# Overlapping the last neighbour sum of the first layer with the start of that layer's dense work, with the ring slots rotated and the layer-0 evacuation reordered

A Trainium2 kernel in raw Bass, reviewed for correctness before it was run.

## The reference

~~~python
import numpy as np
import jax
import jax.numpy as jnp
def _softmax(x, axis=-1):
    return jax.nn.softmax(x, axis=axis)
def _gelu(x):
    return jax.nn.gelu(x, approximate=True)
def _silu(x):
    return jax.nn.silu(x)
def _sigmoid(x):
    return jax.nn.sigmoid(x)
def _layernorm(x, axis=-1, eps=1e-05):
    m = jnp.mean(x, axis=axis, keepdims=True)
    v = jnp.var(x, axis=axis, keepdims=True)
    return (x - m) / jnp.sqrt(v + eps)
def _scatter_add(tgt, idx, src, axis=0):
    return tgt.at[idx].add(src)
def _segment_sum(src, seg, n):
    return jax.ops.segment_sum(src, seg, n)
kernel_name = 'mk_gnn_resnorm_d4_gnn_r32_fb7b30'
def setup_inputs(seed: int=0):
    np.random.seed(seed)
    _w = jnp.asarray
    def _rec_inputs():
        import jax
        import jax.numpy as jnp
        _gk = jax.random.key(seed)
        x = -0.000202 + 1 * jax.random.normal(jax.random.fold_in(_gk, 1), (3125, 128), jnp.float32)
        _s = jax.random.randint(jax.random.fold_in(_gk, 2), (50000,), 0, 3125, jnp.int32)
        _d = jax.random.randint(jax.random.fold_in(_gk, 3), (50000,), 0, 3125, jnp.int32)
        _loop = jnp.arange(3125, dtype=jnp.int32)
        src = jnp.concatenate([_s, _d, _loop])
        dst = jnp.concatenate([_d, _s, _loop])
        _o = jnp.argsort(dst, stable=True)
        src = src[_o]
        dst = dst[_o]
        edge_attr_6 = 0.00011001 + 1.00018 * jax.random.normal(jax.random.fold_in(_gk, 12), (103125, 6), jnp.float32)
        edge_weight = jax.random.uniform(jax.random.fold_in(_gk, 15), (103125,), jnp.float32, 0.0, 0.999998)
        return (x, src, dst, edge_attr_6, edge_weight)
    x, src, dst, edge_attr_6, edge_weight = _rec_inputs()
    def _L0_gnn_setup():
        import jax, jax.numpy as jnp
        import numpy as np
        N_NODES = 50000
        N_EDGES = 25000
        D_IN = 128
        D_OUT = 128
        key = jax.random.key(seed)
        ks = jax.random.split(key, 8)
        x = jax.random.normal(ks[0], (N_NODES, D_IN), dtype=jnp.float32)
        edge_index = jax.random.randint(ks[1], (2, N_EDGES), 0, N_NODES, dtype=jnp.int64)
        s = 1.0 / np.sqrt(D_IN)
        so = 1.0 / np.sqrt(D_OUT)
        W1 = jax.random.uniform(ks[2], (D_IN, D_OUT), jnp.float32, -s, s)
        b1 = jax.random.uniform(ks[3], (D_OUT,), jnp.float32, -s, s)
        W2 = jax.random.uniform(ks[4], (D_OUT, D_OUT), jnp.float32, -so, so)
        b2 = jax.random.uniform(ks[5], (D_OUT,), jnp.float32, -so, so)
        Wres = jax.random.uniform(ks[6], (D_IN, D_OUT), jnp.float32, -s, s)
        bres = jax.random.uniform(ks[7], (D_OUT,), jnp.float32, -s, s)
        return {'x': x, 'edge_index': edge_index, 'W1': W1, 'b1': b1, 'W2': W2, 'b2': b2, 'Wres': Wres, 'bres': bres}
    _L0_gnn_all = _L0_gnn_setup()
    _L0_gnn_in = {k: v for k, v in _L0_gnn_all.items() if k in ('W1', 'b1', 'W2', 'b2', 'Wres', 'bres')}
    del _L0_gnn_all
    def _L1_gnn_setup():
        import jax, jax.numpy as jnp
        import numpy as np
        N_NODES = 3125
        N_EDGES = 50000
        D = 128
        def mean_agg(x, src, dst, n):
            s = jax.ops.segment_sum(x[src], dst, num_segments=n)
            deg = jax.ops.segment_sum(jnp.ones(src.shape[0], x.dtype), dst, num_segments=n)
            return s / jnp.maximum(deg, 1.0)[:, None]
        def gin_layer(x, Wa, ba, Wb, bb):
            h = x @ Wa.T + ba
            h = h @ Wb.T + bb
            return jax.nn.relu(h)
        key = jax.random.key(seed)
        ks = jax.random.split(key, 8)
        sc = 1.0 / np.sqrt(D)
        return {'features': jax.random.normal(ks[0], (N_NODES, D), jnp.float32), 'src': jax.random.randint(ks[1], (N_EDGES,), 0, N_NODES, jnp.int32), 'dst': jax.random.randint(ks[2], (N_EDGES,), 0, N_NODES, jnp.int32), 'W1a': jax.random.normal(ks[3], (D, D), jnp.float32) * sc, 'b1a': jnp.zeros((D,), jnp.float32), 'W1b': jax.random.normal(ks[4], (D, D), jnp.float32) * sc, 'b1b': jnp.zeros((D,), jnp.float32), 'W2a': jax.random.normal(ks[5], (D, D), jnp.float32) * sc, 'b2a': jnp.zeros((D,), jnp.float32), 'W2b': jax.random.normal(ks[6], (D, D), jnp.float32) * sc, 'b2b': jnp.zeros((D,), jnp.float32)}
    _L1_gnn_all = _L1_gnn_setup()
    _L1_gnn_in = {k: v for k, v in _L1_gnn_all.items() if k in ('W1a', 'b1a', 'W1b', 'b1b', 'W2a', 'b2a', 'W2b', 'b2b')}
    del _L1_gnn_all
    def _L2_gnn_setup():
        import jax, jax.numpy as jnp
        import numpy as np
        N, D, E = (50000, 128, 25000)
        NUM_ITERS = 4
        EPS = 0.1
        GAMMA = 0.1
        key = jax.random.key(seed)
        k1, k2, k3, k4, k5, k6 = jax.random.split(key, 6)
        x = jax.random.normal(k1, (N, D), dtype=jnp.float32)
        edge_index = jax.random.randint(k2, (2, E), 0, N, dtype=jnp.int64)
        edge_weight = jax.random.uniform(k3, (E,), dtype=jnp.float32)
        W = jax.random.normal(k4, (D, D), dtype=jnp.float32) * 0.05
        bias = jax.random.normal(k5, (D,), dtype=jnp.float32) * 0.05
        W_phi = jax.random.normal(k6, (D, D), dtype=jnp.float32) * 0.05
        return {'x': x, 'edge_index': edge_index, 'edge_weight': edge_weight, 'W': W, 'bias': bias, 'W_phi': W_phi}
    _L2_gnn_all = _L2_gnn_setup()
    _L2_gnn_in = {k: v for k, v in _L2_gnn_all.items() if k in ('W', 'bias', 'W_phi')}
    del _L2_gnn_all
    def _L3_gnn_setup():
        import jax, jax.numpy as jnp
        import numpy as np
        N_NODES = 50000
        N_EDGES = 25000
        IN_F = 128
        OUT_F = 128
        EDGE_F = 6
        key = jax.random.key(seed)
        k1, k2, k3, k4, k5, k6, k7 = jax.random.split(key, 7)
        nodeFeatures = jax.random.normal(k1, (N_NODES, IN_F), dtype=jnp.float32)
        edgeIndex = jax.random.randint(k2, (N_EDGES, 2), 0, N_NODES, dtype=jnp.int64)
        edgeFeatures = jax.random.normal(k3, (N_EDGES, EDGE_F), dtype=jnp.float32)
        lim_n = 1.0 / np.sqrt(IN_F)
        lim_e = 1.0 / np.sqrt(EDGE_F)
        W = jax.random.uniform(k4, (IN_F, OUT_F), minval=-lim_n, maxval=lim_n, dtype=jnp.float32)
        b = jax.random.uniform(k5, (OUT_F,), minval=-lim_n, maxval=lim_n, dtype=jnp.float32)
        We = jax.random.uniform(k6, (EDGE_F, OUT_F), minval=-lim_e, maxval=lim_e, dtype=jnp.float32)
        be = jax.random.uniform(k7, (OUT_F,), minval=-lim_e, maxval=lim_e, dtype=jnp.float32)
        return {'nodeFeatures': nodeFeatures, 'edgeIndex': edgeIndex, 'edgeFeatures': edgeFeatures, 'W': W, 'b': b, 'We': We, 'be': be}
    _L3_gnn_all = _L3_gnn_setup()
    _L3_gnn_in = {k: v for k, v in _L3_gnn_all.items() if k in ('W', 'b', 'We', 'be')}
    del _L3_gnn_all
    return {'x': x, 'src': src, 'dst': dst, 'edge_attr_6': edge_attr_6, 'edge_weight': edge_weight, 'L0_gnn_W1': _L0_gnn_in['W1'], 'L0_gnn_b1': _L0_gnn_in['b1'], 'L0_gnn_W2': _L0_gnn_in['W2'], 'L0_gnn_b2': _L0_gnn_in['b2'], 'L0_gnn_Wres': _L0_gnn_in['Wres'], 'L0_gnn_bres': _L0_gnn_in['bres'], 'L1_gnn_W1a': _L1_gnn_in['W1a'], 'L1_gnn_b1a': _L1_gnn_in['b1a'], 'L1_gnn_W1b': _L1_gnn_in['W1b'], 'L1_gnn_b1b': _L1_gnn_in['b1b'], 'L1_gnn_W2a': _L1_gnn_in['W2a'], 'L1_gnn_b2a': _L1_gnn_in['b2a'], 'L1_gnn_W2b': _L1_gnn_in['W2b'], 'L1_gnn_b2b': _L1_gnn_in['b2b'], 'L2_gnn_W': _L2_gnn_in['W'], 'L2_gnn_bias': _L2_gnn_in['bias'], 'L2_gnn_W_phi': _L2_gnn_in['W_phi'], 'L3_gnn_W': _L3_gnn_in['W'], 'L3_gnn_b': _L3_gnn_in['b'], 'L3_gnn_We': _L3_gnn_in['We'], 'L3_gnn_be': _L3_gnn_in['be']}
def reference(x, src, dst, edge_attr_6, edge_weight, L0_gnn_W1, L0_gnn_b1, L0_gnn_W2, L0_gnn_b2, L0_gnn_Wres, L0_gnn_bres, L1_gnn_W1a, L1_gnn_b1a, L1_gnn_W1b, L1_gnn_b1b, L1_gnn_W2a, L1_gnn_b2a, L1_gnn_W2b, L1_gnn_b2b, L2_gnn_W, L2_gnn_bias, L2_gnn_W_phi, L3_gnn_W, L3_gnn_b, L3_gnn_We, L3_gnn_be):
    import jax
    import jax.numpy as jnp
    def _L0_gnn_ref(x, edge_index, W1, b1, W2, b2, Wres, bres):
        import jax, jax.numpy as jnp
        import numpy as np
        N_NODES = 50000
        N_EDGES = 25000
        D_IN = 128
        D_OUT = 128
        src = edge_index[0]
        dst = edge_index[1]
        agg = jax.ops.segment_sum(x[src], dst, num_segments=x.shape[0])
        h = x + agg
        h = jnp.maximum(h @ W1 + b1, 0.0) @ W2 + b2
        res = x @ Wres + bres
        return res + h
    def _L1_gnn_ref(features, src, dst, W1a, b1a, W1b, b1b, W2a, b2a, W2b, b2b):
        import jax, jax.numpy as jnp
        import numpy as np
        N_NODES = 3125
        N_EDGES = 50000
        D = 128
        def mean_agg(x, src, dst, n):
            s = jax.ops.segment_sum(x[src], dst, num_segments=n)
            deg = jax.ops.segment_sum(jnp.ones(src.shape[0], x.dtype), dst, num_segments=n)
            return s / jnp.maximum(deg, 1.0)[:, None]
        def gin_layer(x, Wa, ba, Wb, bb):
            h = x @ Wa.T + ba
            h = h @ Wb.T + bb
            return jax.nn.relu(h)
        n = features.shape[0]
        h = features + mean_agg(features, src, dst, n)
        h = gin_layer(h, W1a, b1a, W1b, b1b)
        h = jax.nn.relu(h)
        h2 = h + mean_agg(h, src, dst, n)
        out = gin_layer(h2, W2a, b2a, W2b, b2b)
        return out
    def _L2_gnn_ref(x, edge_index, edge_weight, W, bias, W_phi):
        import jax, jax.numpy as jnp
        import numpy as np
        N, D, E = (50000, 128, 25000)
        NUM_ITERS = 4
        EPS = 0.1
        GAMMA = 0.1
        n, d = x.shape
        src, dst = (edge_index[0], edge_index[1])
        A = W - W.T - GAMMA * jnp.eye(d, dtype=W.dtype)
        deg = jnp.zeros((n,), dtype=x.dtype).at[dst].add(edge_weight) + 1.0
        dinv = jax.lax.rsqrt(deg)
        norm = dinv[src] * dinv[dst] * edge_weight
        self_norm = dinv * dinv
        def step(xc, _):
            h = xc @ W_phi.T
            neigh = jnp.zeros_like(h).at[dst].add(norm[:, None] * h[src])
            neigh = neigh + self_norm[:, None] * h
            conv = xc @ A.T + neigh + bias
            return (xc + EPS * jnp.tanh(conv), None)
        out, _ = jax.lax.scan(step, x, None, length=NUM_ITERS)
        return out
    def _L3_gnn_ref(nodeFeatures, edgeIndex, edgeFeatures, W, b, We, be):
        import jax, jax.numpy as jnp
        import numpy as np
        N_NODES = 50000
        N_EDGES = 25000
        IN_F = 128
        OUT_F = 128
        EDGE_F = 6
        transformed = nodeFeatures @ W + b
        edgeMsg = edgeFeatures @ We + be
        src = edgeIndex[:, 0]
        dst = edgeIndex[:, 1]
        messages = transformed[src] + edgeMsg
        aggregated = jax.ops.segment_sum(messages, dst, num_segments=nodeFeatures.shape[0])
        return jax.nn.relu(aggregated)
    edge_index = jnp.stack([src, dst])
    edge_index_t = jnp.stack([src, dst], axis=1)
    x = _layernorm(x + _L0_gnn_ref(x, edge_index, L0_gnn_W1, L0_gnn_b1, L0_gnn_W2, L0_gnn_b2, L0_gnn_Wres, L0_gnn_bres), axis=-1)
    x = _layernorm(x + _L1_gnn_ref(x, src, dst, L1_gnn_W1a, L1_gnn_b1a, L1_gnn_W1b, L1_gnn_b1b, L1_gnn_W2a, L1_gnn_b2a, L1_gnn_W2b, L1_gnn_b2b), axis=-1)
    x = _layernorm(x + _L2_gnn_ref(x, edge_index, edge_weight, L2_gnn_W, L2_gnn_bias, L2_gnn_W_phi), axis=-1)
    x = _layernorm(x + _L3_gnn_ref(x, edge_index_t, edge_attr_6, L3_gnn_W, L3_gnn_b, L3_gnn_We, L3_gnn_be), axis=-1)
    return x
_drawn_inputs = setup_inputs
def setup_inputs(seed=0):
    import zlib
    import numpy as np
    out = dict(_drawn_inputs(seed))
    spreads = {'L1_gnn_b1a': (0.0, 0.1),
     'L1_gnn_b1b': (0.0, 0.1),
     'L1_gnn_b2a': (0.0, 0.1),
     'L1_gnn_b2b': (0.0, 0.1)}
    factors = {'edge_weight': 8.0, 'L0_gnn_b1': 4.302, 'L2_gnn_bias': 6.26}
    for name, (base, spread) in spreads.items():
        noise = np.random.default_rng([zlib.crc32(name.encode()), seed]).standard_normal(out[name].shape)
        drawn = base * np.exp(spread * noise) if base else spread * noise
        out[name] = jnp.asarray(drawn.astype(out[name].dtype))
    for name, factor in factors.items():
        out[name] = (out[name] * factor).astype(out[name].dtype)
    return out
~~~

## The kernel before

This version passed the check below.

Parts that the change does not touch are left out, as marked.

~~~python
from contextlib import ExitStack
import concourse.bass as bass
from concourse import mybir
F32 = mybir.dt.float32
F16 = mybir.dt.float16
BF16 = mybir.dt.bfloat16
I32 = mybir.dt.int32
U32 = mybir.dt.uint32
ALU = mybir.AluOpType
ACT = mybir.ActivationFunctionType
AX = mybir.AxisListType.X
NODES = 3125
EDGES = 103125
D = 128
NP = 125
NC = NODES // NP
SLOTS = 64
PAIRS = (NC + 1) // 2
BT4 = 5
BLOCK = 256
WIN = BT4 * BLOCK
NBLK = BT4 * -(-(EDGES + SLOTS) // WIN)
FIND = 8
FINDS = -(-NC // FIND)
EP = NBLK * BLOCK
FE = 8
BATCH = 128 // FE
LO = NC + 1
UNITS = 15
SLOTS3 = 3
UNIT_AT = tuple(25 * (u // 3) + (0, 9, 17)[u % 3] for u in range(UNITS)) + (NP,)
UNITS_TO = (4, 8, 12, UNITS)
STEP_AT = tuple(UNIT_AT[u] for u in (0,) + UNITS_TO)
STEPS = len(STEP_AT) - 1
HALF_AT = STEP_AT[::2]
SUM_BANK = 7
GRP = 4
GROUP_AT = (0, 4, 8, 12, 16, 20, 23, NC)
GROUPS = len(GROUP_AT) - 1
GCOL = GRP * NP
REC_AT = (0, 3, 6, 11, 16, 21, NC)
RECS = len(REC_AT) - 1
KCH = 5
W_KS = ((0, 12), (12, NC))
ROUNDS = 8
S8_REST = FE * (NC - BATCH)
EPS_LN = 1e-5
GAMMA = 0.1
EPS_STEP = 0.1
WEIGHT_MAX = 1000.0
X_MAX = 60.0
X_SCALE = 1024.0
L1_MAX = 1.0
TILES = EP // 128
ORDERED = -(-EDGES // 128)
ROUND_MAGIC = 1.5 * 2 ** 23
def chunks_of(g):
    return GROUP_AT[g + 1] - GROUP_AT[g]
def groups_to(k):
    return sum(a < k for a in GROUP_AT[:-1])
def recs_to(k):
    return sum(a < k for a in REC_AT[:-1])
def layer_of(r):
    return [0, 1, 1, 2, 2, 2, 2, 3][r]
def build_program(nc, x, edge_pairs, edge_w, dst_blocks, edge_feats, w, out):
    ctx = ExitStack()
    with ctx:
        def sb(name, shape, dt=F32):
            return ctx.enter_context(nc.sbuf_tensor(name, shape, dt))
        def sem(name):
            return ctx.enter_context(nc.semaphore(name))
        count_mats = nc.dram_tensor("count_mats", (PAIRS, 2, 128, NC * NP), F16).ap()
        weight_mats = nc.dram_tensor("weight_mats", (PAIRS, 2, 128, NC * NP), F32).ap()
        inv_row = nc.dram_tensor("inv_row", (NC, NP), F32).ap()
        table = nc.dram_tensor("edge_table", (EP, 3), F32).ap()
        ps = ctx.enter_context(nc.psum_tensor("ps", [128, 8, 512], F32))
# ... lines 77 to 81 left out
        XT = sb("XT", [D, NODES])
# ... lines 83 to 93 left out
        WT = {k: sb("sbT_" + k, [D, D]) for k in ("L1_W1b", "L1_W2b", "L2_W", "L2_Wphi")}
        RAW = ("L1_W1a", "L1_W2a") + tuple(WT)
# ... lines 96 to 115 left out
        ARENA = 155520
        arena = sb("arena", [128, ARENA // 4])
        def at(off, parts, shape, dt=F32):
            size = 4 if dt in (F32, I32, U32) else 2
            n = 1
# ... lines 121 to 147 left out
        REC_MAX = max(z - a for a, z in zip(REC_AT, REC_AT[1:]))
# ... lines 149 to 153 left out
        STG_C = NC * 2 * NP
# ... lines 155 to 157 left out
        STEP_MAX = max(z - a for a, z in zip(STEP_AT, STEP_AT[1:]))
        hot_hi = [at(75000 + 8704 * i, 128, [STEP_MAX, 128], F16) for i in range(2)]
        HALF_MAX = max(z - a for a, z in zip(HALF_AT, HALF_AT[1:]))
# ... lines 161 to 171 left out
        RING = 4
# ... lines 173 to 177 left out
        Y = [at(108000 + 2048 * i, NP, [GRP, D]) for i in range(2)]
        Z = [at(112096 + 2048 * i, NP, [GRP, D]) for i in range(2)]
# ... lines 180 to 195 left out
        h_dram = nc.dram_tensor("h_rows", (NODES, D), F32).ap()
        def parts(r):
            return parts_odd if r % 2 else parts_even
        def rows32(r):
# ... lines 200 to 250 left out
        mats_out = sem("mats_out")
        agg0_done = sem("agg0_done")
        sum0_out = sem("sum0_out")
        rep_ps = sem("rep_ps")
        rep_ok = sem("rep_ok")
# ... lines 256 to 268 left out
        g_stored = sem("g_stored")
        slot_in = [sem(f"slot_in{i}") for i in range(RING)]
        item_used = sem("item_used")
        t1_ready = sem("t1_ready")
        s1_done = sem("s1_done")
        t2_ready = sem("t2_ready")
        s2_done = sem("s2_done")
        s2_read = sem("s2_read")
        pre_tanh = sem("pre_tanh")
        tanh_ok = sem("tanh_ok")
        var_ready = sem("var_ready")
        std_ready = sem("std_ready")
        v_ready = sem("v_ready")
        scale_ready = sem("scale_ready")
        hi_ok = sem("hi_ok")
        parts_ready = sem("parts_ready")
        s3_done = sem("s3_done")
        xt_ready = sem("xt_ready")
        y_ready = sem("y_ready")
        y_out = [sem(f"y_out{i}") for i in range(2)]
        items = [(r, g, m) for r in range(1, ROUNDS) for g in range(GROUPS)
                 for m in ((0, 1) if layer_of(r) == 2 else (0,))]
        item_no = {it: i for i, it in enumerate(items)}
        SUMS_PAD = 8
        OUT_PAD = 4
        def by_mode(eng, fast, general):
            eng.wait_ge(mode_ok, 1)
# ... lines 296 to 302 left out
        def _(sp):
# ... lines 304 to 314 left out
            for a, z in ((0, 112), (112, NP)):
                sp.dma_start(Xn[a:z, :, :], rows[a:z]).then_inc(x_in, 16)
            for i, k in enumerate(("L0_b1", "L1_b1a", "L1_b2a")):
                sp.dma_start(bcol[:, i:i + 1], w[k].rearrange("(d o) -> d o", o=1),
# ... lines 319 to 338 left out
            def fast_loads():
                sp.sem_inc(stg_free, 2)
                sp.wait_ge(deg_ok, 1)
                sp.dma_start(inv_row.rearrange("c t -> t c"), inv_n[:, :],
                             allow_slow_non_contiguous=True).then_inc(inv_out, 16)
                with sp.Fori(0, PAIRS) as q:
                    sp.wait_ge(counts_out, UNITS * q + UNITS)
                    sp.dma_start(count_mats[bass.ds(q, 1)].rearrange("a j p n -> p (a j) n"),
# ... lines 347 to 351 left out
                                 .rearrange("p a (j n) -> p (a j) n", j=2)).then_inc(mats_out, 16)
                    sp.wait_ge(mats_out, 32 * q + 32)
                    sp.sem_inc(stg_free, 1)
                sp.wait_ge(inv_out, 16)
                sp.wait_ge(hots_ok, STEPS * PAIRS)
                row = inv_row.rearrange("c t -> (c t)").rearrange("(o n) -> o n", o=1)
                full = GROUPS - 2
                sp.dma_start(inv_deg[:, 0:full, 0:GCOL],
                             row[:, 0:full * GCOL].rearrange("o (g n) -> o g n", n=GCOL).to_broadcast([D, full, GCOL])).then_inc(inv_in, 16)
                for g in range(full, GROUPS):
                    a, z = NP * GROUP_AT[g], NP * GROUP_AT[g + 1]
                    sp.dma_start(inv_deg[:, g, 0:z - a], row[:, a:z].to_broadcast([D, z - a])).then_inc(inv_in, 16)
                sp.wait_ge(sum0_out, PAIRS + 1)
                for i, (r, g, m) in enumerate(items):
                    n, cs = chunks_of(g), slice(GROUP_AT[g], GROUP_AT[g + 1])
                    if i >= RING:
                        over_w = r == 7 and i - item_no[(7, 0, 0)] < RING and i % 2 == 0
                        sp.wait_ge(item_used, i - RING + (2 if over_w else 1))
                    if layer_of(r) == 2:
                        a, z = (NP * k for k in W_KS[m])
                        sp.dma_start(ring_w[i % RING][:, 0:n, :, :].rearrange("p c k n -> p c (k n)"),
                                     weight_mats.rearrange("a j p n -> (a j) p n")[cs, :, a:z].rearrange("c p n -> p c n")).then_inc(slot_in[i % RING], 16)
                    else:
                        sp.dma_start(ring_c[i % RING][:, 0:n, :, :].rearrange("p c k n -> p c (k n)"),
                                     count_mats.rearrange("a j p n -> (a j) p n")[cs].rearrange("c p n -> p c n")).then_inc(slot_in[i % RING], 16)
                stores()
            by_mode(sp, fast_loads, general)
        @block.gpsimd
        def _(pool):
            nc.gpsimd.iota(node_no, [[NC, 128]], base=-(NODES // 2), channel_multiplier=0,
                           allow_small_or_imprecise_dtypes=True)
            nc.gpsimd.memset(blk_ones, 1.0).then_inc(node_no_ok, 1)
            nc.gpsimd.memset(ident[:, :], 0.0)
            nc.gpsimd.memset(eps_col[:, :], EPS_LN)
            nc.gpsimd.memset(one_col[:, :], 1.0)
            nc.gpsimd.iota(dval[:, :], [[1, FINDS * FIND]], base=0, channel_multiplier=NC,
# ... lines 388 to 442 left out
        def _(dve):
# ... lines 444 to 474 left out
            for i in range(FINDS):
# ... lines 476 to 479 left out
                v.tensor_scalar(ptr3[:, cs], ptrf[:, cs], 3.0, None, ALU.mult)
                v.tensor_scalar(ptr8[:, cs], ptrf[:, cs], float(FE), None, ALU.mult).then_inc(ptr_ok, 1)
            dve.wait_ge(order_in, 32)
            link(v.tensor_tensor(after, after, here, ALU.subtract))
# ... lines 484 to 595 left out
            def split(r, g, n, src, general):
                if general:
                    if r and g == 0:
                        dve.wait_ge(g_stored, 16 * r)
                    v.tensor_copy(g_rows[:, GROUP_AT[g]:GROUP_AT[g] + n, :], src).then_inc(parts_ready, 1)
                    dve.wait_ge(parts_ready, GROUPS * r + g + 1)
                    return
                to = parts(r + 1)
                cs = slice(GROUP_AT[g], GROUP_AT[g] + n)
                link(v.tensor_copy(to[:, 0, cs, :], src))
                v.tensor_tensor(to[:, 1, cs, :], src, to[:, 0, cs, :], ALU.subtract).then_inc(parts_ready, 1)
            def scaled(r, g, n, src, z, scale, general):
                if general:
                    link(v.tensor_tensor(z, src, scale, ALU.mult))
                    split(r, g, n, z, True)
                else:
                    v.tensor_tensor(rows32(r + 1)[:, GROUP_AT[g]:GROUP_AT[g] + n, :], src, scale, ALU.mult).then_inc(parts_ready, 1)
            def first_sum(q, general):
                r, g = divmod(q, GROUPS)
# ... lines 615 to 647 left out
            def finish(q, general):
# ... lines 649 to 658 left out
                if r == 0:
                    v.tensor_tensor(y, pc, bias(0), ALU.add).then_inc(s2_read, 1)
                    dve.wait_ge(s2_read, q + 1)
                    layer_norm(xn, y, i, n).then_inc(v_ready, 1)
                    dve.wait_ge(v_ready, q + 1)
                    split(r, g, n, xn, general)
                elif r == 1:
# ... lines 666 to 668 left out
                    dve.wait_ge(s2_read, q + 1)
                    v.tensor_scalar(y, y, 0.0, None, ALU.max).then_inc(v_ready, 1)
                    dve.wait_ge(v_ready, q + 1)
                    split(r, g, n, y, general)
                elif r == 2:
# ... lines 674 to 676 left out
                    link(v.scalar_tensor_tensor(y, y, 0.0, xn, ALU.max, ALU.add))
                    layer_norm(xn, y, i, n).then_inc(v_ready, 1)
                    dve.wait_ge(v_ready, q + 1)
                    v.tensor_copy(Cn[:, cs, :], xn)
                    scaled(r, g, n, xn, z, scale, general)
                elif layer_of(r) == 2:
# ... lines 683 to 688 left out
                    if r < 6:
                        v.scalar_tensor_tensor(cn, z, EPS_STEP, cn, ALU.mult, ALU.add).then_inc(v_ready, 1)
                        dve.wait_ge(v_ready, q + 1)
                        scaled(r, g, n, cn, z, scale, general)
                    else:
                        link(v.scalar_tensor_tensor(cn, z, EPS_STEP, cn, ALU.mult, ALU.add))
                        link(v.tensor_tensor(y, cn, xn, ALU.add))
                        layer_norm(xn, y, i, n).then_inc(v_ready, 1)
                        dve.wait_ge(v_ready, q + 1)
                        split(r, g, n, xn, general)
                else:
# ... lines 700 to 704 left out
            def moments_0(g):
                i, n = g % 2, chunks_of(g)
                y = Y[i][:, 0:n, :]
                pc = ps[0:NP, 4 + i, :].rearrange("p (c f) -> p c f", f=D)[:, 0:n, :]
# ... lines 709 to 714 left out
                for c in range(n):
                    ins = v.bn_aggr(mv[:, i, c, :], stats[:, i, c, :])
                ins.then_inc(var_ready, 1)
                lns[0] += 1
            def scales_0(g):
                i, n = g % 2, chunks_of(g)
                dve.wait_ge(std_ready, g + 1)
                link(v.reciprocal(rstd[:, i, 0:n], std[:, i, 0:n]))
                v.scalar_tensor_tensor(shift[:, i, 0:n], mv[:, i, 0:n, 0], -1.0, rstd[:, i, 0:n],
                                       ALU.mult, ALU.mult).then_inc(scale_ready, 1)
            def rest_0(g):
                cs = slice(GROUP_AT[g], GROUP_AT[g + 1])
                dve.wait_ge(hi_ok, g + 1)
                v.tensor_tensor(parts(1)[:, 1, cs, :], Xn[:, cs, :], parts(1)[:, 0, cs, :], ALU.subtract).then_inc(parts_ready, 1)
                dve.sem_inc(t1_ready, 1)
            def attributes(c):
                buf = attrs[c % 3][0:NP]
                link(v.tensor_scalar(slot_used, slot_no, S8[:, c, 0:1], None, ALU.is_lt))
                dve.wait_ge(attrs_in[c % 3], 16 * (c // 3 + 1))
                link(v.tensor_tensor(buf, buf, slot_used.unsqueeze(2).to_broadcast([NP, SLOTS, FE]), ALU.mult))
                v.tensor_reduce(S8[:, c, 2:FE], buf[:, :, 2:FE].rearrange("p s f -> p f s"), AX, ALU.add).then_inc(attrs_ok, 1)
            def spread_w8():
                v.tensor_tensor(W8_by_chunk, W8_rep[:, :].unsqueeze(1).to_broadcast([128, BATCH, D]),
                                own_chunk[:, :].unsqueeze(2).to_broadcast([128, BATCH, D]), ALU.mult).then_inc(w8_ok, 1)
            def fast():
# ... lines 740 to 743 left out
                dve.wait_ge(col_ok, 16)
                with dve.Fori(1, PAIRS) as q:
                    for half in range(2):
                        produce(q, half)
# ... lines 748 to 756 left out
                for q in range(GROUPS, ROUNDS * GROUPS):
                    first_sum(q, False)
                    finish(q, False)
                    if layer_of(q // GROUPS) == 2 and q - 3 * GROUPS < NC:
                        attributes(q - 3 * GROUPS)
                        if q - 3 * GROUPS == NC - 1:
# ... lines 763 to 810 left out
        def _(act):
            s = nc.scalar
            act.wait_ge(table_out, 16)
            for k, t in Wn.items():
                act.dma_start(t[:, :], w[k]).then_inc(w_in, 16)
            for i, k in enumerate(RAW):
                act.dma_start(raw_w[:, i, :], w[k]).then_inc(w_in, 16)
            for i, k in enumerate(("L0_b2", "L0_bres", "L1_b1b", "L1_b2b", "L2_bias")):
                act.dma_start(brow[:, i, :], w[k].rearrange("(o d) -> o d", o=1).to_broadcast([128, D])).then_inc(w_in, 16)
            for g in range(GROUPS):
                n = chunks_of(g) * NP
                act.wait_ge(xt_ps, g + 1)
                s.activation(XT[:, NP * GROUP_AT[g]:NP * GROUP_AT[g] + n], ps[:, 6 + g % 2, 0:n], ACT.Copy).then_inc(xt0_ok, 1)
            act.wait_ge(x_in, 32)
            s.activation(parts_even[:, 0], Xn[:, :, :], ACT.Copy, scale=X_SCALE).then_inc(round_ok, 1)
            def record_columns(b):
                g, k = divmod(b, 4)
                n = min(4, PAIRS - 4 * g)
                act.wait_ge(col_ps, b + 1 if g < 3 else 16)
                src = record_bank(b, n).rearrange("p (q t) -> p q t", t=NP).unsqueeze(3).to_broadcast([128, n, NP, 2])
                if k == 1:
# ... lines 832 to 838 left out
            for i, k in enumerate(WT):
                if k != "L2_W":
                    act.wait_ge(wt_ps, len(WT))
                    s.activation(WT[k][:, :], ps[:, 4, i * D:i * D + D], ACT.Copy).then_inc(wt_copied, 1)
            for b in range(4, 8):
                record_columns(b)
            act.wait_ge(fold_ps, 1)
            s.activation(L1_W[0][:, :], ps[:, 5, 0:D], ACT.Copy)
            s.activation(L1_W[1][:, :], ps[:, 5, D:2 * D], ACT.Copy).then_inc(fold_copied, 1)
            for b in range(8, 16):
                record_columns(b)
            act.wait_ge(deg_ok, 1)
            s.activation(degr[:, :], degr[:, :], ACT.Sqrt).then_inc(sq_ok, 1)
            def relu_bias(q):
                r, g = divmod(q, GROUPS)
                n = chunks_of(g) * NP
                act.wait_ge(s1_done, q + 1)
                if q >= 2:
                    act.wait_ge(s2_done, q - 1)
                s.activation(T2[q % 2][:, 0:n], ps[:, 2 + q % 2, 0:n], ACT.Relu,
                             bias=bcol[:, 0:1]).then_inc(t2_ready, 1)
            def columns(q):
                r, g = divmod(q, GROUPS)
                n = chunks_of(g) * NP
                act.wait_ge(s3_done, q + 1)
                s.activation(XT[:, NP * GROUP_AT[g]:NP * GROUP_AT[g] + n], ps[:, 6 + q % 2, 0:n], ACT.Copy).then_inc(xt_ready, 1)
            def fast():
                def sums_of(u, weight):
# ... lines 867 to 869 left out
                def leave(q, odd, u):
                    cols = slice(UNIT_AT[u], UNIT_AT[u + 1])
                    act.wait_ge(sums_ok, UNITS * q + u + 1 + SUMS_PAD)
                    s.activation(stg_c[odd].rearrange("p j k t -> p k j t")[:, :, :, cols], sums_of(u, 0),
                                 ACT.Copy).then_inc(counts_out, 1)
                    s.activation(stg_w[odd].rearrange("p j k t -> p k j t")[:, :, :, cols], sums_of(u, 1),
                                 ACT.Copy).then_inc(weights_out, 1)
                def sum_out(q):
                    act.wait_ge(agg0_done, q + 3)
                    s.activation(sum0[:, bass.ds(q * (2 * NP), 2 * NP)], ps[:, SUM_BANK, 0:2 * NP], ACT.Copy,
                                 scale=1.0 / X_SCALE).then_inc(sum0_out, 1)
                def pair(q, odd, first=False):
                    act.wait_ge(stg_free, q + 1)
                    act.wait_ge(agg0_done, q + 1)
                    for u in range(UNITS):
                        leave(q, odd, u)
                    if not first:
                        sum_out(q - 1)
                act.sem_inc(sum0_out, 1)
                pair(0, 0, first=True)
                with act.Fori(1, PAIRS, 2) as q:
                    pair(q, 1)
                    pair(q + 1, 0)
                sum_out(PAIRS - 1)
                after_build(False)
            def general():
                act.wait_ge(deg_ok, 2)
                s.activation(degr[:, :], degr[:, :], ACT.Sqrt).then_inc(sq_ok, 1)
                after_build(True)
            def after_build(general):
                def take_degrees(g):
                    n = chunks_of(g) * NP
                    act.wait_ge(rep_ps, g + 1)
                    s.activation(inv_deg[:, g, 0:n], ps[:, g % 2, 0:n], ACT.Copy).then_inc(rep_ok, 1)
                if general:
                    for g in range(GROUPS):
                        take_degrees(g)
                lns = [0]
                if not general:
                    relu_bias(0)
                    for g in range(GROUPS):
                        i, n, cs = g % 2, chunks_of(g), slice(GROUP_AT[g], GROUP_AT[g + 1])
                        if g + 1 < GROUPS:
                            relu_bias(g + 1)
                        act.wait_ge(var_ready, g + 1)
                        s.activation(std[:, i, 0:n], mv[:, i, 0:n, 1], ACT.Sqrt, bias=eps_col[0:NP, :]).then_inc(std_ready, 1)
                        if g:
                            columns(g - 1)
                        act.wait_ge(scale_ready, g + 1)
                        for c in range(n):
                            ins = s.activation(Xn[:, GROUP_AT[g] + c, :], Y[i][:, c, :], ACT.Identity,
                                               bias=shift[:, i, c:c + 1], scale=rstd[:, i, c:c + 1])
                        ins.then_inc(v_ready, 1)
                        act.wait_ge(v_ready, g + 1)
                        s.activation(parts(1)[:, 0, cs, :], Xn[:, cs, :], ACT.Copy).then_inc(hi_ok, 1)
                    lns[0] = GROUPS
                for q in range(0 if general else GROUPS, ROUNDS * GROUPS):
                    r, g = divmod(q, GROUPS)
                    i, n = q % 2, chunks_of(g)
                    if r == 0:
                        relu_bias(q)
                    if r == 7 and g == 0:
                        act.wait_ge(s8_ps, 1)
                        s.activation(S8T[:, 0, :], ps[:, 3, 0:NP], ACT.Copy)
                        s.activation(S8T[0:S8_REST, 1, :], ps[0:S8_REST, 3, NP:2 * NP], ACT.Copy).then_inc(s8_ok, 1)
                    if not general and 1 <= q and (q - 1) // GROUPS < 7:
                        columns(q - 1)
                    if layer_of(r) == 2:
                        act.wait_ge(pre_tanh, q - 3 * GROUPS + 1)
                        s.activation(Z[i][:, 0:n, :], Y[i][:, 0:n, :], ACT.Tanh).then_inc(tanh_ok, 1)
                    if r in (0, 2, 6, 7):
                        lns[0] += 1
                        act.wait_ge(var_ready, lns[0])
                        s.activation(std[:, i, 0:n], mv[:, i, 0:n, 1], ACT.Sqrt, bias=eps_col[0:NP, :]).then_inc(std_ready, 1)
                    if general and r < 6:
                        columns(q)
            by_mode(act, fast, general)
        @block.tensor
        def _(pe):
# ... lines 949 to 991 left out
            t.matmul(ps[:, SUM_BANK, 0:D], eights[:, :], W8[:, :], start=True, stop=True).then_inc(w8_ps, 1)
            for b in range(8, 16):
                record_rows(b)
            def product1(q, general=False):
                r, g = divmod(q, GROUPS)
                n = chunks_of(g)
                bank = 2 + q % 2
                if r == 0:
                    if q >= 2:
                        pe.wait_ge(t2_ready, q - 1)
                    if general:
                        pe.wait_ge(t1_ready, q + 1)
                    rhs = T1[q % 2][:, 0:n * NP] if general else sum0[:, NP * GROUP_AT[g]:NP * GROUP_AT[g] + n * NP]
                    t.matmul(ps[:, bank, 0:n * NP], Wn["L0_W1"][:, :], rhs, start=True, stop=True).then_inc(s1_done, 1)
                    return
                if layer_of(r) == 1:
                    return
                if q - 2 < 3 * GROUPS:
                    pe.wait_ge(t2_ready, GROUPS)
                elif q - 2 < 7 * GROUPS:
                    pe.wait_ge(s2_read, q - 1)
                if layer_of(r) == 2:
                    pe.wait_ge(t1_ready, q + 1)
                    for c in range(n):
                        ins = t.matmul(ps[0:NP, bank, c * D:c * D + D], T1[q % 2][:, c * NP:c * NP + NP],
                                       WT["L2_Wphi"][:, :], start=True, stop=True)
                    ins.then_inc(s1_done, 1)
                elif g == 0:
                    if not general:
                        pe.wait_ge(attrs_ok, NC)
# ... lines 1022 to 1025 left out
            def product2(q):
                r, g = divmod(q, GROUPS)
                n = chunks_of(g)
                if q >= 2:
                    pe.wait_ge(s2_read, q - 1)
# ... lines 1031 to 1061 left out
            def transposes(q):
                r, g = divmod(q, GROUPS)
                pe.wait_ge(v_ready, q + 1)
                if q >= 2:
                    pe.wait_ge(xt_ready, q - 1)
# ... lines 1067 to 1077 left out
            def aggregate(q):
                r, g = divmod(q, GROUPS)
                n = chunks_of(g) * NP
                o = ps[:, q % 2, 0:n]
                if q >= GROUPS + 2:
                    pe.wait_ge(t1_ready, q - 1)
                def count_steps(slot, k0, loop):
                    for kk in range(KCH):
                        k = k0 + kk
                        for j in range(2):
                            ks = bass.ds(k, 1) if loop else slice(k, k + 1)
                            rhs = slot[:, 0:chunks_of(g), ks, :].rearrange("p c a n -> p c (a n)")
                            lhs = xs[:, j, ks, :].rearrange("p a f -> p (a f)")
                            ins = t.matmul(o, lhs, rhs, start=(not loop and k == 0 and j == 0),
                                           stop=(not loop and k == NC - 1 and j == 1))
                    return ins
                def weight_steps(slot, m, ks):
                    for k in ks:
                        rhs = slot[:, 0:chunks_of(g), k - W_KS[m][0], :]
                        ins = t.matmul(o, xs[:, k, :], rhs, start=(k == 0), stop=(k == NC - 1))
                    return ins
                def earlier_1():
                    if q >= 1:
                        product1(q - 1)
                    if q >= 2 and (q - 2) // GROUPS < 7:
                        transposes(q - 2)
                def earlier_2():
                    if q >= 1:
                        product2(q - 1)
                if layer_of(r) == 2:
                    xs = rows32(r)
                    i = item_no[(r, g, 0)]
                    slot = ring_w[i % RING][0:NP]
                    pe.wait_ge(slot_in[i % RING], 16 * (i // RING + 1))
                    need_parts(r, g, 4)
                    weight_steps(slot, 0, range(0, 4))
                    earlier_1()
                    need_parts(r, g, 8)
                    weight_steps(slot, 0, range(4, 8))
                    earlier_2()
                    need_parts(r, g, 12)
                    weight_steps(slot, 0, range(8, 12)).then_inc(item_used, 1)
                    slot = ring_w[(i + 1) % RING][0:NP]
                    pe.wait_ge(slot_in[(i + 1) % RING], 16 * ((i + 1) // RING + 1))
                    for a, z in zip(GROUP_AT[3:], GROUP_AT[4:]):
                        need_parts(r, g, z)
                        ins = weight_steps(slot, 1, range(a, z))
                    ins.then_inc(item_used, 1)
                else:
                    xs = parts(r)
                    i = item_no[(r, g, 0)]
                    slot = ring_c[i % RING][0:NP]
                    pe.wait_ge(slot_in[i % RING], 16 * (i // RING + 1))
                    need_parts(r, g, KCH)
                    count_steps(slot, 0, False)
                    earlier_1()
                    need_parts(r, g, 2 * KCH)
                    count_steps(slot, KCH, False)
                    earlier_2()
                    need_parts(r, g, 4 * KCH)
                    with pe.Fori(2 * KCH, 4 * KCH, KCH) as k0:
                        count_steps(slot, k0, True)
                    need_parts(r, g, NC)
                    count_steps(slot, 4 * KCH, False).then_inc(item_used, 1)
            pe.wait_ge(flag_ok, 1)
            pe.wait_ge(w8_ok, 1)
            t.matmul(ps[0:1, SUM_BANK, 0:1], flags[:, 0:1], one_col[:, :], start=True, stop=True).then_inc(flag_ps, 1)
            def spread_degrees(g):
                if g >= 2:
                    pe.wait_ge(rep_ok, g - 1)
                for c in range(chunks_of(g)):
                    k = GROUP_AT[g] + c
                    ins = t.matmul(ps[:, g % 2, c * NP:c * NP + NP], inv_n[:, k:k + 1].to_broadcast([NP, 128]),
                                   ident[0:NP, 0:NP], start=True, stop=True)
                ins.then_inc(rep_ps, 1)
            def fast():
# ... lines 1154 to 1157 left out
                pe.sem_inc(weights_out, OUT_PAD)
                pe.sem_inc(agg0_done, 2)
                def sum_counts(q, counts, ks):
                    o = ps[:, SUM_BANK, 0:2 * NP]
                    for k in ks:
                        if k == 0:
                            pe.wait_ge(sum0_out, q + 1)
                        for j in range(2):
                            ins = t.matmul(o, parts_even[:, j, k, :], counts[:, :, k, :],
                                           start=(k == 0 and j == 0), stop=(k == NC - 1 and j == 1),
                                           skip_group_check=True)
                        if k == NC - 1:
                            ins.then_inc(agg0_done, 1)
                def pair(q, counts):
                    for u in range(UNITS):
                        step = sum(UNIT_AT[u] >= a for a in STEP_AT) - 1
                        b = step % 2
                        if counts is not None:
                            if u == 1:
                                pe.wait_ge(counts_out, UNITS * q)
                            if u % SLOTS3 == 1:
                                k0 = KCH * (u // SLOTS3)
                                sum_counts(q - 1, counts, range(k0, k0 + KCH))
                        if UNIT_AT[u] == STEP_AT[step]:
                            pe.wait_ge(hots_ok, STEPS * q + step + 1)
                        pe.wait_ge(weights_out, UNITS * q + u - SLOTS3 + 1 + OUT_PAD)
                        bank = 2 * (u % SLOTS3)
                        for T in range(UNIT_AT[u], UNIT_AT[u + 1]):
                            o, e = 2 * LO * (T - UNIT_AT[u]), T - STEP_AT[step]
                            half = step // 2
                            e_lo = T - HALF_AT[half]
                            for a, z in ((0, 2), (2, 3)):
                                for j in range(2):
                                    rows = slice(SLOTS * j, SLOTS * j + SLOTS)
                                    ins = t.matmul(ps[:, bank + j, o + (LO if a else 0):o + 2 * LO], hot_hi[b][rows, e, :],
                                                   hot_lo[half][rows, a:z, e_lo, :],
                                                   start=(T == UNIT_AT[u] and not a), stop=False, skip_group_check=True)
                        ins.then_inc(sums_ok, 1)
                pair(0, None)
                with pe.Fori(1, PAIRS) as q:
                    pair(q, stg_all[0:NP, bass.ds((q + 1) % 2, 1), 0:STG_C // 2].bitcast(F16)
                         .rearrange("p a (j k t) -> p (a j) k t", j=2, k=NC))
                pe.wait_ge(counts_out, UNITS * PAIRS)
                sum_counts(PAIRS - 1, stg_c[(PAIRS - 1) % 2][0:NP], range(NC))
                pe.wait_ge(weights_out, UNITS * PAIRS + OUT_PAD)
                pe.wait_ge(sum0_out, PAIRS + 1)
                product1(0)
                for g in range(1, GROUPS):
                    if g < GROUPS - 1:
                        product1(g)
                    product2(g - 1)
                    if g >= 2:
                        transposes(g - 2)
                for q in range(GROUPS, ROUNDS * GROUPS):
                    aggregate(q)
                product1(ROUNDS * GROUPS - 1)
                product2(ROUNDS * GROUPS - 1)
            def general():
                pe.wait_ge(wt_ok, 1)
                pe.wait_ge(w8_ok, 1)
                pe.wait_ge(col_ok, 16)
                pe.wait_ge(g_consts, 1)
                pe.sem_inc(g_used, 2)
                def sums(a, lhs, n_part, own_rows):
                    for g in range(GROUPS):
                        n = chunks_of(g) * NP
                        t.matmul(ps[0:n_part, g, 0:n], g_zero[:, 0:n_part], g_node[:, NP * GROUP_AT[g]:NP * GROUP_AT[g] + n],
                                 start=True, stop=False, skip_group_check=True)
                    if own_rows:
                        for c in range(NC):
                            own = groups_to(c + 1) - 1
                            o = (c - GROUP_AT[own]) * NP
                            t.matmul(ps[:, own, o:o + NP], g_rows[:, c, :], ident[0:NP, 0:NP],
                                     start=False, stop=False, skip_group_check=True)
                    with pe.Fori(0, TILES // 2) as i:
                        for j in range(2):
# ... lines 1234 to 1236 left out
                            for g in range(GROUPS):
                                n = chunks_of(g) * NP
                                ins = t.matmul(ps[0:n_part, g, 0:n], lhs[j], g_hot[j][:, NP * GROUP_AT[g]:NP * GROUP_AT[g] + n],
                                               start=False, stop=False, skip_group_check=True)
                            ins.then_inc(g_used, 1)
                pe.wait_ge(parts0_ok, 1)
# ... lines 1243 to 1264 left out
_WEIGHTS = {
# ... lines 1266 to 1272 left out
def kernel(**inputs):
# ... lines 1274 to 1292 left out
    aps = {k: nc.dram_tensor("in_" + k, a.shape, mybir.dt.from_np(a.dtype), kind="ExternalInput").ap()
           for k, a in arrays.items()}
    out = nc.dram_tensor("out", (NODES, D), F32, kind="ExternalOutput").ap()
# ... lines 1296 to 1300 left out
~~~

## The change

The neighbour sum of the final pair covers only one real chunk, so it is taken out of the serial tail of the matrix build. The tensor engine now computes it in five slices between the layer-0 products, into its own PSUM bank, and ScalarE copies it out after group 4, just before the last group needs it. The ring is rotated by two slots so the first two count loads can start while the last staging buffer is still being read. The high-part copy of layer 0 moves from ScalarE to VectorE, and the transposes run one group later to shorten waits.

~~~diff
--- before.py
+++ after.py
@@ -33,8 +33,9 @@
 STEP_AT = tuple(UNIT_AT[u] for u in (0,) + UNITS_TO)
 STEPS = len(STEP_AT) - 1
 HALF_AT = STEP_AT[::2]
 SUM_BANK = 7
+LAST_BANK = 1
 GRP = 4
 GROUP_AT = (0, 4, 8, 12, 16, 20, 23, NC)
 GROUPS = len(GROUP_AT) - 1
 GCOL = GRP * NP
@@ -279,9 +280,8 @@
         var_ready = sem("var_ready")
         std_ready = sem("std_ready")
         v_ready = sem("v_ready")
         scale_ready = sem("scale_ready")
-        hi_ok = sem("hi_ok")
         parts_ready = sem("parts_ready")
         s3_done = sem("s3_done")
         xt_ready = sem("xt_ready")
         y_ready = sem("y_ready")
@@ -360,20 +360,22 @@
                              row[:, 0:full * GCOL].rearrange("o (g n) -> o g n", n=GCOL).to_broadcast([D, full, GCOL])).then_inc(inv_in, 16)
                 for g in range(full, GROUPS):
                     a, z = NP * GROUP_AT[g], NP * GROUP_AT[g + 1]
                     sp.dma_start(inv_deg[:, g, 0:z - a], row[:, a:z].to_broadcast([D, z - a])).then_inc(inv_in, 16)
-                sp.wait_ge(sum0_out, PAIRS + 1)
+                sp.wait_ge(sum0_out, PAIRS)
                 for i, (r, g, m) in enumerate(items):
                     n, cs = chunks_of(g), slice(GROUP_AT[g], GROUP_AT[g + 1])
+                    if i == RING // 2:
+                        sp.wait_ge(sum0_out, PAIRS + 1)
                     if i >= RING:
                         over_w = r == 7 and i - item_no[(7, 0, 0)] < RING and i % 2 == 0
                         sp.wait_ge(item_used, i - RING + (2 if over_w else 1))
                     if layer_of(r) == 2:
                         a, z = (NP * k for k in W_KS[m])
-                        sp.dma_start(ring_w[i % RING][:, 0:n, :, :].rearrange("p c k n -> p c (k n)"),
+                        sp.dma_start(ring_w[(i + RING // 2) % RING][:, 0:n, :, :].rearrange("p c k n -> p c (k n)"),
                                      weight_mats.rearrange("a j p n -> (a j) p n")[cs, :, a:z].rearrange("c p n -> p c n")).then_inc(slot_in[i % RING], 16)
                     else:
-                        sp.dma_start(ring_c[i % RING][:, 0:n, :, :].rearrange("p c k n -> p c (k n)"),
+                        sp.dma_start(ring_c[(i + RING // 2) % RING][:, 0:n, :, :].rearrange("p c k n -> p c (k n)"),
                                      count_mats.rearrange("a j p n -> (a j) p n")[cs].rearrange("c p n -> p c n")).then_inc(slot_in[i % RING], 16)
                 stores()
             by_mode(sp, fast_loads, general)
         @block.gpsimd
@@ -723,9 +725,10 @@
                 v.scalar_tensor_tensor(shift[:, i, 0:n], mv[:, i, 0:n, 0], -1.0, rstd[:, i, 0:n],
                                        ALU.mult, ALU.mult).then_inc(scale_ready, 1)
             def rest_0(g):
                 cs = slice(GROUP_AT[g], GROUP_AT[g + 1])
-                dve.wait_ge(hi_ok, g + 1)
+                dve.wait_ge(v_ready, g + 1)
+                link(v.tensor_copy(parts(1)[:, 0, cs, :], Xn[:, cs, :]))
                 v.tensor_tensor(parts(1)[:, 1, cs, :], Xn[:, cs, :], parts(1)[:, 0, cs, :], ALU.subtract).then_inc(parts_ready, 1)
                 dve.sem_inc(t1_ready, 1)
             def attributes(c):
                 buf = attrs[c % 3][0:NP]
@@ -889,9 +892,8 @@
                 pair(0, 0, first=True)
                 with act.Fori(1, PAIRS, 2) as q:
                     pair(q, 1)
                     pair(q + 1, 0)
-                sum_out(PAIRS - 1)
                 after_build(False)
             def general():
                 act.wait_ge(deg_ok, 2)
                 s.activation(degr[:, :], degr[:, :], ACT.Sqrt).then_inc(sq_ok, 1)
@@ -907,22 +909,25 @@
                 lns = [0]
                 if not general:
                     relu_bias(0)
                     for g in range(GROUPS):
-                        i, n, cs = g % 2, chunks_of(g), slice(GROUP_AT[g], GROUP_AT[g + 1])
+                        i, n = g % 2, chunks_of(g)
                         if g + 1 < GROUPS:
                             relu_bias(g + 1)
                         act.wait_ge(var_ready, g + 1)
                         s.activation(std[:, i, 0:n], mv[:, i, 0:n, 1], ACT.Sqrt, bias=eps_col[0:NP, :]).then_inc(std_ready, 1)
-                        if g:
-                            columns(g - 1)
+                        if g >= 2:
+                            columns(g - 2)
                         act.wait_ge(scale_ready, g + 1)
                         for c in range(n):
                             ins = s.activation(Xn[:, GROUP_AT[g] + c, :], Y[i][:, c, :], ACT.Identity,
                                                bias=shift[:, i, c:c + 1], scale=rstd[:, i, c:c + 1])
                         ins.then_inc(v_ready, 1)
-                        act.wait_ge(v_ready, g + 1)
-                        s.activation(parts(1)[:, 0, cs, :], Xn[:, cs, :], ACT.Copy).then_inc(hi_ok, 1)
+                        if g == GROUPS - 3:
+                            act.wait_ge(agg0_done, PAIRS + 2)
+                            s.activation(sum0[:, (NC - 1) * NP:NC * NP], ps[:, LAST_BANK, 0:NP], ACT.Copy,
+                                         scale=1.0 / X_SCALE).then_inc(sum0_out, 1)
+                    columns(GROUPS - 2)
                     lns[0] = GROUPS
                 for q in range(0 if general else GROUPS, ROUNDS * GROUPS):
                     r, g = divmod(q, GROUPS)
                     i, n = q % 2, chunks_of(g)
@@ -1000,8 +1005,10 @@
                     if q >= 2:
                         pe.wait_ge(t2_ready, q - 1)
                     if general:
                         pe.wait_ge(t1_ready, q + 1)
+                    elif g == GROUPS - 1:
+                        pe.wait_ge(sum0_out, PAIRS + 1)
                     rhs = T1[q % 2][:, 0:n * NP] if general else sum0[:, NP * GROUP_AT[g]:NP * GROUP_AT[g] + n * NP]
                     t.matmul(ps[:, bank, 0:n * NP], Wn["L0_W1"][:, :], rhs, start=True, stop=True).then_inc(s1_done, 1)
                     return
                 if layer_of(r) == 1:
@@ -1098,17 +1105,19 @@
                     return ins
                 def earlier_1():
                     if q >= 1:
                         product1(q - 1)
+                    if q == GROUPS:
+                        transposes(q - 3)
                     if q >= 2 and (q - 2) // GROUPS < 7:
                         transposes(q - 2)
                 def earlier_2():
                     if q >= 1:
                         product2(q - 1)
                 if layer_of(r) == 2:
                     xs = rows32(r)
                     i = item_no[(r, g, 0)]
-                    slot = ring_w[i % RING][0:NP]
+                    slot = ring_w[(i + RING // 2) % RING][0:NP]
                     pe.wait_ge(slot_in[i % RING], 16 * (i // RING + 1))
                     need_parts(r, g, 4)
                     weight_steps(slot, 0, range(0, 4))
                     earlier_1()
@@ -1116,18 +1125,18 @@
                     weight_steps(slot, 0, range(4, 8))
                     earlier_2()
                     need_parts(r, g, 12)
                     weight_steps(slot, 0, range(8, 12)).then_inc(item_used, 1)
-                    slot = ring_w[(i + 1) % RING][0:NP]
+                    slot = ring_w[(i + 1 + RING // 2) % RING][0:NP]
                     pe.wait_ge(slot_in[(i + 1) % RING], 16 * ((i + 1) // RING + 1))
                     for a, z in zip(GROUP_AT[3:], GROUP_AT[4:]):
                         need_parts(r, g, z)
                         ins = weight_steps(slot, 1, range(a, z))
                     ins.then_inc(item_used, 1)
                 else:
                     xs = parts(r)
                     i = item_no[(r, g, 0)]
-                    slot = ring_c[i % RING][0:NP]
+                    slot = ring_c[(i + RING // 2) % RING][0:NP]
                     pe.wait_ge(slot_in[i % RING], 16 * (i // RING + 1))
                     need_parts(r, g, KCH)
                     count_steps(slot, 0, False)
                     earlier_1()
@@ -1196,19 +1205,29 @@
                 pair(0, None)
                 with pe.Fori(1, PAIRS) as q:
                     pair(q, stg_all[0:NP, bass.ds((q + 1) % 2, 1), 0:STG_C // 2].bitcast(F16)
                          .rearrange("p a (j k t) -> p (a j) k t", j=2, k=NC))
+                def sum_last(ks):
+                    counts = stg_c[(PAIRS - 1) % 2][0:NP, 0]
+                    for k in ks:
+                        for j in range(2):
+                            ins = t.matmul(ps[:, LAST_BANK, 0:NP], parts_even[:, j, k, :], counts[:, k, :],
+                                           start=(k == 0 and j == 0), stop=(k == NC - 1 and j == 1),
+                                           skip_group_check=True)
+                    if NC - 1 in ks:
+                        ins.then_inc(agg0_done, 1)
                 pe.wait_ge(counts_out, UNITS * PAIRS)
-                sum_counts(PAIRS - 1, stg_c[(PAIRS - 1) % 2][0:NP], range(NC))
                 pe.wait_ge(weights_out, UNITS * PAIRS + OUT_PAD)
-                pe.wait_ge(sum0_out, PAIRS + 1)
+                pe.wait_ge(sum0_out, PAIRS)
                 product1(0)
                 for g in range(1, GROUPS):
                     if g < GROUPS - 1:
                         product1(g)
                     product2(g - 1)
-                    if g >= 2:
-                        transposes(g - 2)
+                    if g <= NC // KCH:
+                        sum_last(range(KCH * (g - 1), KCH * g))
+                    if g >= 3:
+                        transposes(g - 3)
                 for q in range(GROUPS, ROUNDS * GROUPS):
                     aggregate(q)
                 product1(ROUNDS * GROUPS - 1)
                 product2(ROUNDS * GROUPS - 1)
~~~

## The check

The check is the build for the chip, then a run in the instruction-level simulator with its race detector on. The run must end, and the outputs must be finite and agree with the reference within bounds. The ways it can end:

A. it passes
B. a data race: two accesses to the same memory (SBUF, PSUM or DRAM) that nothing orders, a PSUM bank conflict among them
C. a semaphore race: a wait that different increments can meet, or an increment or clear that is not ordered with a wait and can change what the wait sees
D. deadlock or hang: instructions wait on each other for ever, whether the build finds the cycle, the simulator stops, or the run times out
E. NaN or inf turns up in an output or on the way
F. wrong values: finite, but they differ from the reference by more than the check allows
G. a read of memory that was never written or still holds another tile's data, or an access out of bounds
H. the build refuses the kernel: no space, an operand or instruction that the hardware rules do not allow, or a check of the builder such as low-precision accumulation
I. the chip stops the program with an error

## The review, before the run

**Semaphore counts.** `sum0_out` starts at 1, and `sum_out(0..11)` inside the pairs brings it to 13 = `PAIRS`. The new copy makes it 14. `agg0_done` starts at 2, reaches 14 after `sum_counts(0..11)`, and 15 after `sum_last`, which matches `act.wait_ge(agg0_done, PAIRS + 2)`. Each of these two semaphores has one incrementing engine.

**sum_last coverage.** Trips g=1..5 cover k=0..24, and only the last slice increments. Half 0 of `stg_c[0]` is chunk 24, written to `sum0` columns 3000:3125. `product1(5)` ends at column 2875, so only `product1(6)` needs the new columns, and it waits for 14. Safe.

**Ring rotation.** Writer and reader both use `(i + RING // 2) % RING`, and `slot_in` stays indexed by `i % RING`. Rotating by two keeps parity, so `over_w` and the unequal weight halves still match. Slots 0 and 1 are filled only after `sum0_out` 14, which protects the staging that `sum_last` reads. The offsets are partly hidden, but `hot_hi` at 75000 fits staging below it and the parity-0 half in the first two slots. Earlier `mats_out` waits and the drained units cover slots 2 and 3.

**rest_0.** `v_ready` replaces `hi_ok`. `link` orders the copy before the subtract, and `parts_ready` follows both. Reuse of `Y` and `shift` is ordered at least as before.

**Transposes and columns.** The loop does transposes 0..3, `aggregate(7)` does 4 and 5, and `aggregate(8)` does 6. ScalarE does columns 0..4 in its loop, then 5, then 6. At ACT g=4, `columns(2)` needs PE trip 5. At g=5, `relu_bias(6)` needs `product1(6)`, which needs the g=4 copy. No cycle is visible.

**Bank 1 before sum_last.** Build units used banks 0 to 5. `weights_out` at `UNITS * PAIRS + OUT_PAD` says all were evacuated. Safe.

**Bank 1 after sum_last: least trusted.** ScalarE reads `ps[:, LAST_BANK, 0:NP]` at the end of its g=4 trip. The next writer is `aggregate(7)`: `o = ps[:, q % 2, 0:n]` with q=7 is also bank 1. Its first matmul has `start=True` and covers columns 0:500, including the 125 being read.

The waits the tensor engine has passed by then are these:
- `product2(5)` needs `relu_bias(5)`, which is at the start of ACT's g=4 trip, and `s2_read` 4.
- `transposes(3)` needs `v_ready` 4 (ACT g=3) and `xt_ready` 2 (`columns(1)`, ACT g=3).
- `slot_in[0]` comes from a load issued after `sum0_out` 13, not 14.
- `need_parts(1, 0, KCH)`, body hidden, should need groups 0 and 1 only, through `parts_ready` from VectorE.
- The `t1_ready` guard applies only for `q >= GROUPS + 2`.

None follows the bank-1 read. The wait that would, `pe.wait_ge(sum0_out, PAIRS + 1)`, sits in `product1(6)`, called from `earlier_1()` after `count_steps(slot, 0, False)` has already written bank 1.

The order can really invert. After `relu_bias(5)`, ACT still waits for `var_ready` 5, takes the square root, runs `columns(2)`, waits for `scale_ready` 5 and does four normalisations before the read. PE has only `product2(5)` and four transposes before `aggregate(7)`, if the ring load has landed. The Trainium skill's PSUM page says two engines on the same bank and quadrant must be ordered by software. Bank 0 would be covered, since `aggregate(8)` comes after `product1(6)`.

**Numerics and shapes.** Operands keep the same dtypes and partition counts, and the scale is still `1.0 / X_SCALE`. If the overwrite goes uncaught, chunk 24 of `sum0` gets wrong finite values.

Chances: A 9%, B 80%, C 1%, D 3%, E 1%, F 4%, G 1%, H 1%, I 0%.

Forecast: B

## The result

The version failed with a data race.

~~~text
PsumBankConflict: PSUM bank conflict (core 0): PE WRITE(ps) and the earlier Activation READ(ps) both use PSUM bank 1, partitions 0-31, and nothing orders them: the earlier instruction is Activation instruction #482 and engine PE is only synchronized with Activation instructions through #475. Two engines may not access one 2048-byte PSUM bank within the same 32-partition quadrant at the same time, reads included and whether or not their bytes overlap (here partitions 0-127 on Activation and 0-127 on PE): the bank is one single-ported RAM per partition and the hardware does not arbitrate. On trn2 the NEFF runs to completion and NRT reports TRAINIUM_NC_ERROR_TYPE_PSUM_COLLISION (NRT_EXEC_COMPLETED_WITH_ERR, code 1004), a colliding read can return corrupted data and a colliding Activation or DVE write is mostly dropped; measured for every pairing of a PE write, an Activation read or write and a DVE read or write in one block, clean across quadrants and across banks. Order the two with a semaphore wait, or put them on different banks. (neuron-cc's scheduler fences such pairs, in a pass concourse does not run; Tile serializes the accesses to each PSUM bank.)
Prior Instruction I-4664 : ACT Activation wait:S[agg0_done]>=15 out=[dt.float32@x_buf_set+3084:[[3334, 128], [1, 125]]] in=[dt.float32@ps_set+512:[[4096, 128], [1, 125]], 0, 0.0009765625, 0] func=ActivationFunctionType.Copy  update:S[sum0_out]++1
Current Instruction I-6689 :  PE Matmult wait:S[parts_ready]>=2 out=[dt.float32@ps_set+512:[[4096, 128], [1, 500]]] in=[dt.float16@arena_set+25000:[[77760, 125], [3125, 4], [1, 125]], dt.float16@arena_set+58096:[[77760, 125], [1, 128]]] start_tensor_calc=True stop_tensor_calc=False tile_size=(128, 128) tile_position=(0, 0) 
~~~

## The repair

A later version passed the same check. Against the failing version:

~~~diff
--- before.py
+++ after.py
@@ -28,19 +28,19 @@
 LO = NC + 1
 UNITS = 15
 SLOTS3 = 3
 UNIT_AT = tuple(25 * (u // 3) + (0, 9, 17)[u % 3] for u in range(UNITS)) + (NP,)
 UNITS_TO = (4, 8, 12, UNITS)
 STEP_AT = tuple(UNIT_AT[u] for u in (0,) + UNITS_TO)
 STEPS = len(STEP_AT) - 1
 HALF_AT = STEP_AT[::2]
 SUM_BANK = 7
-LAST_BANK = 1
+LAST_BANK = 0
 GRP = 4
 GROUP_AT = (0, 4, 8, 12, 16, 20, 23, NC)
 GROUPS = len(GROUP_AT) - 1
 GCOL = GRP * NP
 REC_AT = (0, 3, 6, 11, 16, 21, NC)
 RECS = len(REC_AT) - 1
 KCH = 5
 W_KS = ((0, 12), (12, NC))
 ROUNDS = 8
~~~

## Why

**The conflict**

The change gave the last neighbour sum its own bank with `LAST_BANK = 1`. ScalarE reads that bank through `ps[:, LAST_BANK, 0:NP]` at the end of its trip `g == GROUPS - 3`, which is g=4. The tool's earlier instruction is this copy: it waits for `S[agg0_done]>=15`, reads `ps_set+512` (512 fp32 words in, so bank 1), and increments `sum0_out`.

The next writer of bank 1 is the first matmul of `aggregate(7)`. There `o = ps[:, q % 2, 0:n]` with q=7 gives bank 1. The tool's second instruction fits:
- It writes 500 columns at `ps_set+512` with `start_tensor_calc=True`.
- It takes four chunks of counts.
- It waits for `S[parts_ready]>=2`. `groups_to(5)` is 2 because two groups, those starting at chunks 0 and 4, start below 5, which fits `need_parts(r, g, KCH)`.

**Why nothing orders the two**

On `sum0_out`, the build tail on PE waits for no more than 13, by `pe.wait_ge(sum0_out, PAIRS)`. The copy makes it 14. The wait for 14 on PE is `pe.wait_ge(sum0_out, PAIRS + 1)` inside `product1(6)`. That is called from `earlier_1()` in `aggregate(7)`, after `count_steps(slot, 0, False)` has already written bank 1.

The ring load could have carried the order, but the same change lets SP issue the first two loads at 13. The wait for 14 comes only at `i == RING // 2`. So `slot_in[0]` says nothing about the copy.

The instruction numbers agree. Counting back from the copy as #482, in code order, group 4's four normalisations are #478 to #481. Then `columns(2)` is #477, the square root #476 and `relu_bias(5)` #475. The tool says PE is synchronized through #475. `relu_bias(5)` feeds `product2(5)`, which PE issues before `aggregate(7)`. This count assumes that waits are not numbered separately, and the wait inside `product2` is among the lines left out.

**The repair**

One line changes: `LAST_BANK = 0`. After the sum, the next writer of bank 0 is `aggregate(8)`. PE reaches it only after `aggregate(7)`, and therefore after `product1(6)` has waited for `sum0_out` 14. The copy is the increment that makes it 14.

The other users in this stretch stay clear of bank 0. `product1` uses banks 2 and 3, and `moments_0` reads 4 and 5. `columns` reads 6 and 7, and `aggregate(7)` uses 1. Before the sum, bank 0 belonged to the build units, whose copies are covered by `pe.wait_ge(weights_out, UNITS * PAIRS + OUT_PAD)`.

This is a cure. An existing semaphore wait now stands between the read and the next write, and no wait is added. The rest of the failing version, including ring rotation, `rest_0` and later transposes, is unchanged and passed with this one line.

**Not settled**

The failing run does not show whether the two accesses overlapped in simulated time, nor what values would have come out. Keeping bank 1 and waiting for `sum0_out` 14 before `aggregate(7)` would also order the pair by the code shown. That is not run.

## On a chip

It could do harm on a chip: the Trainium skill's PSUM page says a PE write and a ScalarE read on one bank and quadrant at the same time raise a collision error and the read mostly returns wrong data. By the code, a write that lands before the read also replaces the sum for chunk 24, because the first matmul has `start=True` over columns 0:500. Whether the two meet in a given run depends on timing that nothing here shows.

## The review in hindsight

The forecast was right, and the tool named the same two instructions. The deciding step was to list what PE had passed before `aggregate(7)` and compare each item with the bank-1 copy. "`slot_in[0]` comes from a load issued after `sum0_out` 13, not 14" closed the ring route. "called from `earlier_1()` after `count_steps(slot, 0, False)` has already written bank 1" showed that the right wait stood on the wrong side of the write.

The review took `product2(5)` with `relu_bias(5)` as the latest tie to ScalarE, and the tool's #475 against #482 fits that by count. Its reading of the hidden `need_parts` as groups 0 and 1 fits `S[parts_ready]>=2`. It also observed that bank 0 would be covered, which is the repair that passed. No real flaw in the argument stands out.

## What to carry to other kernels

When a change moves a result into another PSUM bank, find the next writer of that bank in the writing engine's program order and check that the wait on the reader's increment stands before that write. A wait on the right semaphore a few instructions later does not help. When a wait before a load is relaxed in the same change, ask what else that load's completion was ordering. Columns that do not overlap give no protection, because the conflict is per bank and quadrant.
